# Four transformer layers with self- and cross-attention and mixture of experts

A Trainium2 kernel in raw Bass, and a series of changes to it. Each change is traced through the code, then its result is given.

Each engine runs its own program in one block, and counted semaphores are the only ordering between engines; `BASE` gives every layer the counts that earlier layers have left. An attention layer is software-pipelined: `body(p)` covers two batches in `L.steps` steps, with a prologue, a loop over p = 1 and 2, and an epilogue. TensorE writes scores into the two `SC` tensors, turned probabilities into `TP`, context into `CO` and projection rounds into `RD`. VectorE empties the rounds, finds the maxima and applies norms, ScalarE computes exponentials, and GpSimd stages the context and mask and computes the inverse deviations. Feed-forward layers work on chunks of 512 rows, and the expert layer adds one group's product at a time from `TP` into `X`, counted by `taken`.

## The inputs

The reference program's inputs, by name, type and shape:

~~~text
x: float32 [8, 256, 128]
ctx_1024: float32 [8, 64, 128]
mask_BxSxS2_bk0: bool [8, 256, 64]
L0_xattn_ln1_g: float32 [128]
L0_xattn_ln1_b: float32 [128]
L0_xattn_ln2_g: float32 [128]
L0_xattn_ln2_b: float32 [128]
L0_xattn_ln3_g: float32 [128]
L0_xattn_ln3_b: float32 [128]
L0_xattn_a1_wq: float32 [128, 128]
L0_xattn_a1_wk: float32 [128, 128]
L0_xattn_a1_wv: float32 [128, 128]
L0_xattn_a1_wo: float32 [128, 128]
L0_xattn_a1_bo: float32 [128]
L0_xattn_a2_wq: float32 [128, 128]
L0_xattn_a2_wk: float32 [128, 128]
L0_xattn_a2_wv: float32 [128, 128]
L0_xattn_a2_wo: float32 [128, 128]
L0_xattn_a2_bo: float32 [128]
L0_xattn_ff_w1: float32 [128, 1024]
L0_xattn_ff_b1: float32 [1024]
L0_xattn_ff_w2: float32 [512, 128]
L0_xattn_ff_b2: float32 [128]
L0_xattn_d_q1: float32 [1]
L0_xattn_d_k1: float32 [1]
L0_xattn_d_v1: float32 [1]
L0_xattn_d_w1: float32 [1]
L0_xattn_d_q2: float32 [1]
L0_xattn_d_k2: float32 [1]
L0_xattn_d_v2: float32 [1]
L0_xattn_d_w2: float32 [1]
L1_xattn_qn_w: float32 [128]
L1_xattn_qn_b: float32 [128]
L1_xattn_cn_w: float32 [128]
L1_xattn_cn_b: float32 [128]
L1_xattn_n2_w: float32 [128]
L1_xattn_n2_b: float32 [128]
L1_xattn_q_w: float32 [128, 128]
L1_xattn_kv_w: float32 [128, 256]
L1_xattn_proj_w: float32 [128, 128]
L1_xattn_proj_b: float32 [128]
L1_xattn_fc1_w: float32 [128, 512]
L1_xattn_fc1_b: float32 [512]
L1_xattn_fc2_w: float32 [512, 128]
L1_xattn_fc2_b: float32 [128]
L2_xattn_W_qkv: float32 [384, 128]
L2_xattn_b_qkv: float32 [384]
L2_xattn_W_o: float32 [128, 128]
L2_xattn_b_o: float32 [128]
L2_xattn_ln_gamma: float32 [128]
L2_xattn_ln_beta: float32 [128]
L3_xattn_sa_wq: float32 [128, 128]
L3_xattn_sa_bq: float32 [128]
L3_xattn_sa_wk: float32 [128, 128]
L3_xattn_sa_bk: float32 [128]
L3_xattn_sa_wv: float32 [128, 128]
L3_xattn_sa_bv: float32 [128]
L3_xattn_sa_wo: float32 [128, 128]
L3_xattn_sa_bo: float32 [128]
L3_xattn_ca_wq: float32 [128, 128]
L3_xattn_ca_bq: float32 [128]
L3_xattn_ca_wk: float32 [128, 128]
L3_xattn_ca_bk: float32 [128]
L3_xattn_ca_wv: float32 [128, 128]
L3_xattn_ca_bv: float32 [128]
L3_xattn_ca_wo: float32 [128, 128]
L3_xattn_ca_bo: float32 [128]
L3_xattn_ln1_g: float32 [128]
L3_xattn_ln1_b: float32 [128]
L3_xattn_ln2_g: float32 [128]
L3_xattn_ln2_b: float32 [128]
L3_xattn_ln3_g: float32 [128]
L3_xattn_ln3_b: float32 [128]
L3_xattn_router_w: float32 [128, 8]
L3_xattn_router_b: float32 [8]
L3_xattn_e_w1: float32 [8, 128, 512]
L3_xattn_e_b1: float32 [8, 512]
L3_xattn_e_w2: float32 [8, 512, 128]
L3_xattn_e_b2: float32 [8, 128]
~~~

## The kernel

This version passes the check below. Parts that the changes do not touch are left out, as marked.

~~~python
from collections import Counter
from contextlib import ExitStack
import numpy as np
import concourse.bass as bass
from concourse import mybir
F32 = mybir.dt.float32
BF16 = mybir.dt.bfloat16
F16 = mybir.dt.float16
U8 = mybir.dt.uint8
I8 = mybir.dt.int8
ALU = mybir.AluOpType
ACT = mybir.ActivationFunctionType
AX = mybir.AxisListType
P = 128
NBATCH = 8
SEQ = 256
CTX = 64
D = 128
H = 16
DH = D // H
QUADS = 4
EXPERTS = 8
FF = 512
EPS = 1e-5
SCALE = float(DH) ** -0.5
MASKED = -1e30
HALF = 1024.0
QMAX = 255.0
UNIT = 1024
CHUNK = 512
NCHUNK = NBATCH * SEQ // CHUNK
class Attention:
    LOOKAHEAD = {"Q": 1, "K": 1, "V": 1, "T": 2, "N": 2, "C": 1}
    def __init__(self, name, over_self, quant=False, causal=False, masked=False, norm="pre", bias=True):
        self.name, self.over_self, self.quant = name, over_self, quant
        self.causal, self.masked, self.norm, self.bias = causal, masked, norm, bias
        self.keys = SEQ if over_self else CTX
        self.heads = UNIT // self.keys
        self.per_batch = 2 * H // self.heads
        self.units = NBATCH * self.per_batch
        self.steps = 2 * self.per_batch
        q, k, gt = (("Q0", 0), ("Q1", 256)), (("K0", 0), ("K1", 256)), (("G", 0), ("T", 256))
        q2, k2, v, g, t_ = (("Q2", 0), ("Q3", 256)), (("K2", 0), ("K3", 256)), (("V", 0),), (("G", 0),), (("T", 0),)
        if over_self and quant:
            self.rounds = [[(("Q0", 0), ("K0", 256))], [], [], [g], [v], [], [t_], []]
        elif over_self:
            self.rounds = [[q], [q2], [k], [g], [k2], [v], [t_], []]
        elif quant:
            self.rounds = [[(("Q0", 0), ("K0", 256))], [v, gt]]
        else:
            self.rounds = [[q, q2], [(("K0", 0), ("V", 256)), gt]]
        self.norm_step = 4 if over_self else 0
        self.norm_end = 5 if over_self else 0
        self.first = -1 if over_self else -2
        self.last = 4
        self.lo, self.hi = 1, 3
        self.parts = {"Q": 1, "K": 2, "V": 1, "T": 0, "G": 0} if quant else {"Q": 0, "K": 1, "V": 0, "T": 0, "G": 0}
        self.table, n, m, s = {}, 0, 0, 0
        for p in range(self.first, self.last + 1):
            for t in range(self.steps):
                for j, items in enumerate(self.rounds[t % self.per_batch]):
                    kinds = [kind[0] for kind, _ in items if 0 <= self.batch(p, t, kind[0]) < NBATCH]
                    if kinds:
                        self.table[p, t, j] = (n, m, s)
                        n, m = n + 1, m + sum(self.parts[kind] for kind in kinds)
                        s += bool(set(kinds) & set("QK")) and not quant
        self.total = (n, m, s)
        a, b = self.table[self.lo, 0, 0], self.table[self.lo + 1, 0, 0]
        self.growth = tuple(y - x for x, y in zip(a, b))
        assert self.growth[0] % 2 == 0
    def batch(self, p, t, kind):
        if kind == "G":
            return 2 * p + (t - 3) // self.per_batch - 1
        if kind == "O":
            return 2 * p + (t - 2) // self.per_batch - 1
        ahead = 0 if kind == "V" and not self.over_self else self.LOOKAHEAD[kind]
        return 2 * p + t // self.per_batch + ahead
    def round(self, p, t, j):
        if isinstance(p, int):
            at = self.table.get((p, t, j))
            return at and (*at, at[0] % 2)
        at = self.table[self.lo, t, j]
        return (*(a + g * (p - self.lo) for a, g in zip(at, self.growth)), at[0] % 2)
    def rounds_before(self, p, t):
        if isinstance(p, int):
            return 1 + max((at[0] for key, at in self.table.items() if key < (p, t, 0)), default=-1)
        t = next(x for x in range(t, self.steps) if self.rounds[x % self.per_batch])
        return self.round(p, t, 0)[0]
    def batch_index(self, p, t):
        return 2 * p + t // self.per_batch
    def run(self, eng, emit):
        for p in range(self.first, self.lo):
            emit(p)
        with eng.Fori(self.lo, self.hi) as p:
            emit(p)
        for p in range(self.hi, self.last + 1):
            emit(p)
class FeedForward:
    def __init__(self, name, gated=False, norm="pre", experts=1):
        self.name, self.gated, self.norm, self.experts = name, gated, norm, experts
        self.tiles = FF // P * experts
        self.chain = 23 if experts > 1 else 0
LAYERS = [
# ... lines 104 to 113 left out
SQUARE = ["a1_q", "a1_k", "a1_v", "a1_o", "a2_q", "a2_k", "a2_v", "a2_o", "x1_v", "x1_o", "x2_v", "x2_o",
          "sa_v", "sa_o", "ca_v", "ca_o"]
STACKED = ["x1", "x2", "sa", "ca"]
COLUMNS = ["a1_g", "a1_b", "a2_g", "a2_b", "f0_g", "f0_b", "x1_g", "x1_b", "f1_g", "f1_b", "sa_g", "sa_b",
           "ca_g", "ca_b", "moe_g", "moe_b", "cn_g", "cn_b"]
ROWS = ["a1_o", "a2_o", "f0_o", "x1_o", "f1_o", "x2_o", "sa_o", "ca_o", "sa_g", "sa_b", "ca_g", "ca_b",
        "moe_g", "moe_b", "out_g", "out_b", "x2_v", "sa_v", "ca_v"]
POST = {"sa": "sa", "ca": "ca", "moe": "moe"}
STEPS = ["q1", "k1", "v1", "w1", "q2", "k2", "v2", "w2"]
def counts(layer):
    if isinstance(layer, FeedForward):
        n = NCHUNK * layer.tiles
        c = dict(bn=NBATCH, stats=NBATCH, eps_added=NBATCH, rstd=NBATCH, z=NBATCH, x_based=NBATCH,
                 chunk_turned=NCHUNK, chunk_hT=NCHUNK, up=n, act=n, down=NCHUNK * layer.experts,
                 taken=NCHUNK * layer.experts)
        if layer.norm == "post":
            c["x_scaled"] = NBATCH
        if layer.gated:
            c["gated"] = n
# ... lines 133 to 136 left out
    late = 0 if layer.quant else n // 2 if layer.causal else n
    c = dict(round_done=layer.total[0], round_free=layer.total[0], part=layer.total[1], hi_part=layer.total[2],
             bn=NBATCH, stats=NBATCH, eps_added=NBATCH, rstd=NBATCH, z=NBATCH, x_based=NBATCH,
             context_out=NBATCH, scored=n, maxed=n, exped=n, summed=n, normed=n, turned=n, late_turned=late,
             landed=n, late_landed=late, valued=n)
    if layer.norm == "post":
        c["x_scaled"] = NBATCH
    if layer.norm == "none":
        for name in ("bn", "stats", "eps_added"):
# ... lines 146 to 148 left out
    if not layer.over_self:
        c["staged"] = NBATCH
    return c
TOTAL, BASE = Counter(), []
for _layer in LAYERS:
    BASE.append(Counter(TOTAL))
    for _name, _count in counts(_layer).items():
        TOTAL[_name] += _count
SEMAPHORES = list(TOTAL)
def live(index, count=NBATCH):
    return not isinstance(index, int) or 0 <= index < count
def wait(eng, sem, value):
    if not isinstance(value, int) or value > 0:
        eng.wait_ge(sem, value)
def wait_apart(eng, sem, value, order):
    eng.wait_ge(sem, value)
    if not isinstance(value, int):
        eng.sem_inc(order, 1)
def build(nc, ins, out):
    with ExitStack() as ctx:
        def sb(name, shape, dtype=F32):
            return ctx.enter_context(nc.sbuf_tensor("sb_" + name, shape, dtype))
        def bank(name, cols=512):
            return ctx.enter_context(nc.psum_tensor("ps_" + name, [P, cols], F32))
        X = sb("X", [P, NBATCH, 2, D])
# ... lines 174 to 192 left out
        minus_half = sb("minus_half", [P, 2])
        ctxT = sb("ctxT", [P, NBATCH, CTX])
        ctx_rows = sb("ctx_rows", [P, 4, D])
        ctxN = sb("ctxN", [P, NBATCH, CTX])
        mask_u8 = sb("mask_u8", [P, NBATCH, 2, CTX], U8)
        mask_b = sb("mask_b", [P, NBATCH, 2, CTX], BF16)
        ff0_up = sb("ff0_up", [P, 2 * FF])
        ff0_down = sb("ff0_down", [P, FF // P, D])
# ... lines 201 to 213 left out
        hT = sb("hT", [P, 2, SEQ])
        ctx_in = sb("ctx_in", [P, 2, 2, CTX])
        mask_in = sb("mask_in", [P, 2, 2, CTX], BF16)
        hi_part = sb("hi_part", [P, 2, 512], F16)
        QS = sb("QS", [P, 2, QUADS, SEQ], F16)
        KS = sb("KS", [P, 2, 512], F16)
        q8 = sb("q8", [P, 2, 512], I8)
        KBD = sb("KBD", [P, 2, H * SEQ], F16)
# ... lines 222 to 230 left out
        E = sb("E", [P, 4, UNIT])
        E16 = sb("E16", [P, 4, UNIT], F16)
        PT = sb("PT", [P, 2, UNIT])
# ... lines 234 to 236 left out
        U = sb("U", [P, 2, CHUNK])
# ... lines 238 to 244 left out
        SC = [bank("scores0", UNIT), bank("scores1", UNIT)]
        TP = [bank("turned0"), bank("turned1")]
        CO = bank("context")
        RD = bank("rounds")
        S = {n: ctx.enter_context(nc.semaphore("s_" + n)) for n in SEMAPHORES}
        loaded = {n: ctx.enter_context(nc.semaphore("s_load_" + n)) for n in ("x", "a", "b", "c", "ff", "moe")}
        dve_order = ctx.enter_context(nc.semaphore("s_dve_order"))
        pool_order = ctx.enter_context(nc.semaphore("s_pool_order"))
        setup_v = ctx.enter_context(nc.semaphore("s_setup_v"))
        setup_p = ctx.enter_context(nc.semaphore("s_setup_p"))
        setup_t = ctx.enter_context(nc.semaphore("s_setup_t"))
        fin = {n: ctx.enter_context(nc.semaphore("s_fin_" + n))
               for n in ("bn", "stats", "eps", "rstd", "z", "scaled", "done", "stored")}
        def col(name):
            i = COLUMNS.index(name)
            return cols[:, i:i + 1]
        def row(name):
            return rows[:, ROWS.index(name), :]
        def w(name):
            return square[:, SQUARE.index(name), :]
        LOADS = {
            "x": [(X[:, :, :, :], ins["x"].rearrange("b (t p) d -> p b t d", p=P))],
            "a": [(cols[:, :], ins["cols"]), (rows[:, :, :].rearrange("p r d -> p (r d)"), ins["rows"].partition_broadcast(P)),
                  (steps[:, :], ins["steps"].partition_broadcast(P)), (ident[:, :], ins["ident"]),
                  (picks[:, :], ins["picks"]), (square[:, :, :], ins["square"])],
            "b": [(ctxT[:, :, :], ins["ctxT"]), (ctx_rows[:, :, :], ins["ctx_rows"]),
                  (causal_f[:, :], ins["causal"]), (mask_u8[:, :, :, :], ins["mask"]),
                  (stack_bias[:, :, :, :], ins["stack_bias"])],
            "c": [(stacked[:, :, :, :, :], ins["stacked"])],
# ... lines 274 to 281 left out
        N_LOADS = {k: 16 * len(v) for k, v in LOADS.items()}
        V_SETUP, P_SETUP, T_SETUP = 24, 10, 4
        block = ctx.enter_context(nc.Block())
        @block.sync
        def _(sp):
            for name in ("x", "a", "b", "c", "ff", "moe"):
                for dst, src in LOADS[name]:
                    sp.dma_start(dst, src).then_inc(loaded[name], 16)
            out_v = out.rearrange("b (t p) d -> p b t d", p=P)
            with sp.Fori(0, NBATCH // 2) as i:
                for u in range(2):
                    b = 2 * i + u
                    sp.wait_ge(fin["done"], b + 1)
                    sp.dma_start(out_v[:, b, :, :], final[:, u, :, :]).then_inc(fin["stored"], 16)
            sp.wait_ge(fin["stored"], 16 * NBATCH)
        @block.tensor
        def _(pe):
            def scores(L, B, p, t):
                n, u, b = L.steps * p + t, t % L.per_batch, t // L.per_batch % 2
                if not live(n, L.units):
                    return
                wait(pe, S["exped"], B["exped"] + n - 1)
                if u == 0:
                    wait(pe, S["round_free"], B["round_free"] + L.rounds_before(p, t))
                tile = slice(P * (u // 4), P * (u // 4) + P) if L.over_self else slice(P * u, P * u + P)
                dst = SC[t % 2]
                if L.over_self:
                    qp, kn = u // 4, P if L.causal and u // 4 == 0 else SEQ
                    q = QS[:, b, 0 if L.quant else u % 4, tile]
                    keys = KBD[:, b, :].rearrange("p (i g k) -> p i g k", i=QUADS, g=4)[:, u % 4]
                    view = dst[:, :].rearrange("p (g k) -> p g k", g=4)
                    for g in (0, 2):
                        last = pe.matmul(view[:, g:g + 2, 0:kn], q, keys[:, g:g + 2, 0:kn], start=True,
                                         stop=not L.causal, skip_group_check=L.causal)
                    if L.causal:
                        for g in (0, 2):
                            last = pe.matmul(view[:, g:g + 2, P * qp:P * qp + P], ident_b[:, :],
                                             causal_b[:, None, :].to_broadcast([P, 2, P]), start=False, stop=True,
                                             skip_group_check=True)
                elif L.quant:
                    for h in (0, 512):
                        last = pe.matmul(dst[:, h:h + 512], QS[:, b, 0, tile], KBD[:, b, h:h + 512],
                                         start=True, stop=True)
                else:
                    for i in range(QUADS):
# ... lines 327 to 329 left out
                    if L.masked:
                        for h in (0, 512):
                            last = pe.matmul(dst[:, h:h + 512].rearrange("p (h k) -> p h k", k=CTX), ident_b[:, :],
                                             mask_in[:, b, u, None, :].to_broadcast([P, 8, CTX]), start=False,
                                             stop=True, skip_group_check=True)
                last.then_inc(S["scored"], 1)
            def turn(L, B, p, t):
                n, u = L.steps * p + t - 2, (t - 2) % L.per_batch
                if not live(n, L.units):
                    return
# ... lines 340 to 360 left out
            def values(L, B, p, t):
                n, u, b = L.steps * p + t - 3, (t - 3) % L.per_batch, (t - 3) // L.per_batch % 2
                if not live(n, L.units):
                    return
# ... lines 365 to 389 left out
            def round_of(L, B, p, t, j):
                at = L.round(p, t, j)
                if at is None:
                    return
                wait(pe, S["round_free"], B["round_free"] + at[0])
                items = [x for x in L.rounds[t % L.per_batch][j] if live(L.batch(p, t, x[0][0]))]
                for kind, c in items:
                    batch, b = L.batch(p, t, kind[0]), L.batch(0, t, kind[0]) % 2
                    dst = RD[:, c:c + SEQ] if c + SEQ <= 512 else RD[:, c:512]
# ... lines 399 to 415 left out
                    elif kind[0] == "Q" or L.over_self:
                        weight = w(f"{L.name}_{kind[0].lower()}") if L.quant else \
                            stacked[:, STACKED.index(L.name), "QK".index(kind[0]), int(kind[1]), :]
                        last = pe.matmul(dst, weight, hT[:, b, :], start=True, stop=True)
                    else:
                        wait(pe, S["staged"], B["staged"] + batch + 1)
                        for i in range(1 if L.quant else QUADS):
                            weight = w(L.name + "_k") if L.quant else stacked[:, STACKED.index(L.name), 1, i, :]
                            last = pe.matmul(dst[:, CTX * i:CTX * i + CTX], weight, ctx_in[:, b, 0, :],
                                             start=True, stop=True)
                last.then_inc(S["round_done"], 1)
            def attention(L, B, after):
                for s in after:
                    wait(pe, S[s], B[s])
                def body(p):
                    for t in range(L.steps):
                        n_rounds = len(L.rounds[t % L.per_batch])
                        scores(L, B, p, t)
                        if n_rounds > 0:
                            round_of(L, B, p, t, 0)
                        turn(L, B, p, t)
                        if n_rounds > 1:
                            round_of(L, B, p, t, 1)
                        values(L, B, p, t)
# ... lines 440 to 444 left out
                def chunk_turn(c):
                    wait(pe, S["z"], B["z"] + 2 * c + 2)
                    wait(pe, S["chunk_hT"], B["chunk_hT"] + c)
                    for i in range(4):
                        last = pe.transpose(RD[:, P * i:P * i + P], z[:, i // 2, i % 2, :], ident[:, :])
                    last.then_inc(S["chunk_turned"], 1)
# ... lines 451 to 479 left out
                def router(c):
                    wait(pe, S["routed"], 3 * c)
                    for i in range(4):
                        last = pe.matmul(CO[:, EXPERTS * i:EXPERTS * i + EXPERTS],
                                         hT[:, i // 2, P * (i % 2):P * (i % 2) + P], router_w[:, :],
                                         start=True, stop=True)
                    last.then_inc(S["logits"], 1)
                def turn_combine(c):
                    wait(pe, S["routed"], 3 * c + 1)
                    for i in range(4):
                        last = pe.transpose(CO[0:EXPERTS, P * i:P * i + P], combine[:, i, :], ident[:, :])
                    last.then_inc(S["logits"], 1)
                def expert_bias(c):
                    wait(pe, S["routed"], 3 * c + 2)
                    for i in range(4):
                        last = pe.matmul(CO[:, P * i:P * i + P], combineT[:, P * i:P * i + P], moe_b2[:, :],
                                         start=True, stop=True)
                    last.then_inc(S["logits"], 1)
# ... lines 498 to 533 left out
        def _(act):
            def hi(L, B, p, t, j):
# ... lines 536 to 539 left out
                r, _, _, h = at
                act.wait_ge(S["round_done"], B["round_done"] + r + 1)
                for kind, c in items:
                    which, quad, layer = "QK".index(kind[0]), int(kind[1]), STACKED.index(L.name)
# ... lines 544 to 580 left out
            def land(L, B, p, t):
                n, u, ring = L.steps * p + t - 2, (t - 2) % L.per_batch, (t - 2) % 2
                if not live(n, L.units) or L.quant or not L.over_self:
                    return
                act.wait_ge(S["turned"], B["turned"] + n + 1)
                wait(act, S["valued"], B["valued"] + n - 1)
                act.activation(PT[:, ring, 0:512], TP[0][:, :], ACT.Copy).then_inc(S["landed"], 1)
                if not (L.causal and u < 4):
                    act.wait_ge(S["late_turned"], B["late_turned"] + late(L, p, t - 2) + 1)
                    act.activation(PT[:, ring, 512:1024], TP[1][:, :], ACT.Copy).then_inc(S["late_landed"], 1)
            def take_context(L, B, p, t):
                if (t - 2) % L.per_batch:
                    return
                batch, b = L.batch(p, t, "O"), L.batch(0, t, "O") % 2
                if not live(batch):
                    return
                act.wait_ge(S["valued"], B["valued"] + L.per_batch * (batch + 1))
                scale = 1.0 if not L.quant else out_scale[:, 0:1] if L.name == "a1" else out_scale[:, 1:2]
                act.activation(context[:, b, :], CO[:, SEQ * b:SEQ * b + SEQ], ACT.Copy, scale=scale)\
                   .then_inc(S["context_out"], 1)
            def attention(L, B):
                def body(p):
                    for t in range(L.steps):
                        exps(L, B, p, t)
                        land(L, B, p, t)
                        take_context(L, B, p, t)
                L.run(act, body)
# ... lines 608 to 633 left out
        def _(dve):
            def norm_stats(B, batch, b, name="bn", name2="stats", sems=S):
                for i in range(2):
                    last = dve.bn_stats(bn[:, b, i, :], X[:, batch, i, :])
                last.then_inc(sems[name], 1)
                wait_apart(dve, sems[name], B[name] + batch + 1, dve_order)
                for i in range(2):
                    last = dve.bn_aggr(mv[:, b, i, :], bn[:, b, i, :])
                last.then_inc(sems[name2], 1)
            def norm_apply(L, B, batch, b, sems=S, plain=False):
                wait(dve, sems["rstd"], B["rstd"] + batch + 1)
                for i in range(2):
                    if plain:
                        last = dve.tensor_copy(z[:, b, i, :], X[:, batch, i, :])
                    else:
                        last = dve.tensor_scalar(z[:, b, i, :], X[:, batch, i, :], mv[:, b, i, 0:1], rstd[:, b, i:i + 1],
                                                 ALU.subtract, ALU.mult)
                last.then_inc(sems["z"], 1)
            def maxima(L, B, p, t):
# ... lines 653 to 656 left out
                src = SC[t % 2][:, :].rearrange("p (h k) -> p h k", k=L.keys)[:, :, 0:kn]
                dve.wait_ge(S["scored"], B["scored"] + n + 1)
                if L.quant:
                    dve.tensor_reduce(neg_raw[:, ring, 0:L.heads], src, AX.X, ALU.max).then_inc(S["raw_max"], 1)
                    dve.wait_ge(S["raw_max"], B["raw_max"] + n + 1)
                    i = 0 if L.name == "a1" else 1
# ... lines 663 to 707 left out
            def round_of(L, B, p, t, j):
# ... lines 709 to 714 left out
                def part(ins):
                    done[0] += 1
                    ins.then_inc(S["part"], 1)
                    dve.wait_ge(S["part"], B["part"] + m + done[0])
                dve.wait_ge(S["round_done"], B["round_done"] + r + 1)
                if not L.quant and any(kind[0] in "QK" for kind, _ in items):
                    dve.wait_ge(S["hi_part"], B["hi_part"] + s + 1)
                for kind, c in items:
# ... lines 723 to 738 left out
                    else:
                        last = stack_item(L, kind, c, b, h, part)
                last.then_inc(S["round_free"], 1)
            def int_item(L, kind, c, b, h, part):
                i = STEPS.index(kind.lower() + L.name[1])
                nk = SEQ if kind == "Q" or L.over_self else CTX
                part(dve.tensor_scalar(q8[:, h, c:c + nk], RD[:, c:c + nk], inv_steps[:, i:i + 1], None, ALU.mult))
                if kind == "Q":
                    return dve.tensor_copy(QS[:, b, 0, :], q8[:, h, c:c + nk])
                part(dve.tensor_copy(KS[:, h, c:c + nk], q8[:, h, c:c + nk]))
                slots = self_slot if L.over_self else ctx_slot
                for slot in range(H):
                    last = dve.tensor_scalar(KBD[:, b, nk * slot:nk * slot + nk], KS[:, h, c:c + nk],
                                             slots[:, slot:slot + 1], None, ALU.mult)
                return last
            def stack_item(L, kind, c, b, h, part):
                which, quad, layer = "QK".index(kind[0]), int(kind[1]), STACKED.index(L.name)
                dst = KS[:, h, c:c + SEQ] if which else QS[:, b, quad, :]
                pieces = [(quad, 0, SEQ)] if L.over_self or which == 0 else [(i, CTX * i, CTX) for i in range(QUADS)]
                if not L.bias:
                    last = dve.tensor_tensor(dst, RD[:, c:c + SEQ], hi_part[:, h, c:c + SEQ], ALU.subtract)
# ... lines 760 to 776 left out
            def value_item(L, c0, b, h, part):
# ... lines 778 to 797 left out
                for i in range(4):
                    rows_, c = slice(CTX * (i % 2), CTX * (i % 2) + CTX), slice(DH * i, DH * i + DH)
                    if L.bias:
                        last = dve.tensor_tensor(dst[rows_, :, i // 2, c], src[rows_, :, c], bias[rows_, :, c], ALU.add)
# ... lines 802 to 804 left out
            def attention(L, B):
                wait(dve, S["round_free"], B["round_free"])
                wait(dve, S["taken"], B["taken"])
                def body(p):
                    for t in range(L.steps):
                        o = t % L.per_batch
                        batch, b = L.batch(p, t, "N"), L.batch(0, t, "N") % 2
# ... lines 812 to 814 left out
                        normalise(L, B, p, t)
                        n_rounds = len(L.rounds[t % L.per_batch])
                        if n_rounds > 0:
                            round_of(L, B, p, t, 0)
# ... lines 819 to 825 left out
            def chunk_hT(L, B, c):
                dve.wait_ge(S["chunk_turned"], B["chunk_turned"] + c + 1)
                dve.tensor_scalar(hT[:, :, :].rearrange("p a k -> p (a k)"), RD[:, :], col(L.name + "_g"),
                                  col(L.name + "_b"), ALU.mult, ALU.add).then_inc(S["chunk_hT"], 1)
            def feed_forward(L, B):
                wait(dve, S["round_free"], B["round_free"])
                wait(dve, S["taken"], B["taken"])
                def take(c, g):
                    group = L.experts * c + g
                    dve.wait_ge(S["down"], B["down"] + group + 1)
                    x = X[:, bass.ds(2 * c, 2), :, :].rearrange("p b t d -> p (b t d)") if not isinstance(c, int) \
                        else X[:, 2 * c:2 * c + 2, :, :].rearrange("p b t d -> p (b t d)")
                    if L.experts == 1:
                        dve.wait_ge(S["x_based"], B["x_based"] + 2 * c + 2)
                        last = dve.tensor_tensor(x, TP[0][:, :], x, ALU.add)
                    else:
                        if g == 0:
                            dve.wait_ge(S["x_based"], B["x_based"] + 2 * c + 2)
                        wait(dve, S["taken"], B["taken"] + group)
                        for i in range(4):
                            xi = x[:, P * i:P * i + P]
                            last = dve.scalar_tensor_tensor(xi, TP[g % 2][:, P * i:P * i + P],
                                                            combine[:, i, g:g + 1], xi, ALU.mult, ALU.add)
                    last.then_inc(S["taken"], 1)
                def gate(c, k):
                    n = L.tiles * c + k
                    dve.wait_ge(S["act"], B["act"] + n + 1)
                    dve.scalar_tensor_tensor(U[:, k % 2, :], SC[k % 2][:, 0:512], ff_bias[:, k:k + 1], act_g[:, k % 2, :],
                                             ALU.add, ALU.mult).then_inc(S["gated"], 1)
                def chunk(c, following):
                    if L.experts > 1:
                        routing(c)
                    for k in range(L.tiles):
                        if L.gated:
                            gate(c, k)
                        if following and k == 0:
                            for b in range(2):
                                norm_stats(B, 2 * c + 2 + b, b)
                        if following and k == 2:
                            for b in range(2):
                                wait(dve, S["x_based"], B["x_based"] + 2 * c + 1 + b)
                                norm_apply(L, B, 2 * c + 2 + b, b)
                        if L.experts > 1 and k % 4 == 3 and k < L.tiles - 1:
                            if k == 19:
                                dve.wait_ge(S["logits"], 3 * c + 2)
                                dve.tensor_copy(combineT[:, :], CO[0:EXPERTS, :]).then_inc(S["routed"], 1)
                            take(c, k // 4)
                            if k == 23:
                                dve.wait_ge(S["logits"], 3 * c + 3)
                                wait(dve, S["taken"], B["taken"] + L.experts * c + 6)
                                x = X[:, bass.ds(2 * c, 2), :, :] if not isinstance(c, int) else X[:, 2 * c:2 * c + 2, :, :]
                                x = x.rearrange("p b t d -> p (b t d)")
                                dve.tensor_tensor(x, CO[:, :], x, ALU.add).then_inc(S["routed"], 1)
                                dve.wait_ge(S["routed"], 3 * c + 3)
                    if following:
                        chunk_hT(L, B, c + 1)
                    take(c, L.experts - 1)
                def routing(c):
                    done = [0]
                    def link(ins):
                        done[0] += 1
                        ins.then_inc(S["chain"], 1)
                        dve.wait_ge(S["chain"], L.chain * c + done[0])
                    def v(i):
                        return route[:, i, :].rearrange("p (t e) -> p t e", e=EXPERTS)
                    def wide(i):
                        return route_s[:, i, :, None].to_broadcast([P, 4, EXPERTS])
                    TT, TR = dve.tensor_tensor, dve.tensor_reduce
                    dve.wait_ge(S["logits"], 3 * c + 1)
                    link(TT(v(0), CO[:, 0:4 * EXPERTS].rearrange("p (t e) -> p t e", e=EXPERTS),
                            router_b[:, None, :].to_broadcast([P, 4, EXPERTS]), ALU.add))
                    link(TR(route_s[:, 0, :], v(0), AX.X, ALU.max))
                    link(TT(v(1), v(0), wide(0), ALU.subtract))
                    assert done[0] == EXP1
# ... lines 900 to 904 left out
                    for k in range(2):
                        probs, top = v(3 if k == 0 else 7), route_s[:, 3 + 3 * k, :]
                        link(TR(top, probs, AX.X, ALU.max))
                        link(TT(v(4), probs, wide(3 + 3 * k), ALU.is_equal))
                        link(TT(v(5), v(4), ranks[:, :, :], ALU.mult))
                        link(TR(route_s[:, 7, :], v(5), AX.X, ALU.max))
                        link(TT(v(8 + k), ranks[:, :, :], wide(7), ALU.is_equal))
                        if k == 0:
# ... lines 913 to 933 left out
            def setup():
                n = [0]
                def link(ins):
                    n[0] += 1
                    ins.then_inc(setup_v, 1)
                    dve.wait_ge(setup_v, n[0])
# ... lines 940 to 947 left out
                link(dve.tensor_copy(ident_b[:, :], ident[:, :]))
                link(dve.reciprocal(inv_steps[:, :], steps[:, :]))
                pair = steps[:, :].rearrange("p (l s) -> p l s", l=2)
                link(dve.tensor_tensor(score_scale[:, :], pair[:, :, 0], pair[:, :, 1], ALU.mult))
                link(dve.tensor_scalar(neg_scale[:, :], score_scale[:, :], -SCALE, None, ALU.mult))
# ... lines 953 to 983 left out
            for i, L in enumerate(LAYERS):
                (attention if isinstance(L, Attention) else feed_forward)(L, BASE[i])
            dve.wait_ge(S["taken"], TOTAL["taken"])
            dve.wait_ge(S["x_based"], TOTAL["x_based"])
            def final_norm(i):
                for u in range(2):
                    norm_stats(Counter(), 2 * i + u, u, sems=fin)
                for u in range(2):
                    wait(dve, fin["scaled"], 2 * i + u - 1)
                    norm_apply(None, Counter(), 2 * i + u, u, sems=fin)
            final_norm(0)
            with dve.Fori(1, NBATCH // 2) as i:
                final_norm(i)
        @block.gpsimd
        def _(pool):
            def inverse_std(B, batch, b, stats="stats", eps="eps_added", sems=S):
                wait_apart(pool, sems[stats], B[stats] + batch + 1, pool_order)
                pool.tensor_scalar(veps[:, b, :], mv[:, b, :, 1], EPS, None, ALU.add).then_inc(sems[eps], 1)
                pool.wait_ge(sems[eps], B[eps] + batch + 1)
                pool.tensor_tensor(rstd[:, b, :], veps[:, b, :], minus_half[:, :], ALU.pow).then_inc(sems["rstd"], 1)
            def base(L, B, batch, b):
                wait_apart(pool, S["z"], B["z"] + batch + 1, pool_order)
                x = X[:, batch, :, :]
                if L.norm == "post":
                    pool.tensor_tensor(x, z[:, b, :, :], row(L.name + "_g")[:, None, :].to_broadcast([P, 2, D]),
                                       ALU.mult).then_inc(S["x_scaled"], 1)
                    wait_apart(pool, S["x_scaled"], B["x_scaled"] + batch + 1, pool_order)
                    name = L.name + "_b"
                else:
                    name = L.name + "_o"
                pool.tensor_tensor(x, x, row(name)[:, None, :].to_broadcast([P, 2, D]), ALU.add)\
                    .then_inc(S["x_based"], 1)
            def stage(L, B, p, t):
                if L.over_self or t % L.per_batch:
                    return
                batch, b = L.batch(p, t, "C"), L.batch(0, t, "C") % 2
                if not live(batch):
                    return
                wait(pool, S["round_done"], B["round_done"] + L.rounds_before(p, t))
                src = (ctxN if L.name == "x1" else ctxT)[:, batch, :]
                last = pool.tensor_copy(ctx_in[:, b, :, :], src[:, None, :].to_broadcast([P, 2, CTX]))
                if L.masked:
                    last = pool.tensor_copy(mask_in[:, b, :, :], mask_b[:, batch, :, :])
                last.then_inc(S["staged"], 1)
            def normalise(L, B, p, t):
                n, ring = L.steps * p + t - 1, (t - 1) % 4
                if not live(n, L.units) or L.over_self or L.quant:
                    return
                pool.wait_ge(S["summed"], B["summed"] + n + 1)
                e = E[:, ring, :].rearrange("p (h k) -> p h k", h=H)
                pool.tensor_tensor(e, e, inv_sum[:, ring, :, None].to_broadcast([P, H, CTX]), ALU.mult)\
                    .then_inc(S["normed"], 1)
            def attention(L, B):
                def body(p):
                    for t in range(L.steps):
                        o = t % L.per_batch
                        batch, b = L.batch(p, t, "N"), L.batch(0, t, "N") % 2
                        if o == L.norm_step and live(batch):
                            if L.norm == "none":
                                pool.sem_inc(S["rstd"], 1)
# ... lines 1044 to 1050 left out
            def feed_forward(L, B):
                with pool.Fori(0, NCHUNK) as c:
                    for b in range(2):
                        inverse_std(B, 2 * c + b, b)
                    for b in range(2):
                        base(L, B, 2 * c + b, b)
# ... lines 1057 to 1070 left out
            for i, L in enumerate(LAYERS):
                (attention if isinstance(L, Attention) else feed_forward)(L, BASE[i])
            def finish(i):
                for u in range(2):
# ... lines 1075 to 1085 left out
            finish(0)
            with pool.Fori(1, NBATCH // 2) as i:
                finish(i)
EXP1, EXP2 = 3, 18
def late(L, p, t):
    if not L.causal:
        return L.steps * p + t
    u = t % L.per_batch
    return (L.steps // 2) * p + (L.per_batch // 2) * (t // L.per_batch) + max(0, u - 4)
def kernel(**inputs):
    import concourse.bacc as bacc
    from concourse.bass_utils import run_bass_kernel_spmd
    a = {k: np.ascontiguousarray(v) for k, v in inputs.items()}
    def stack(weight, over_self):
        if over_self:
            parts = weight.reshape(-1, 4, QUADS, DH).transpose(0, 2, 1, 3).reshape(-1, QUADS, 32)
        else:
            parts = weight.reshape(-1, QUADS, 32)
        return np.tile(parts, (1, 1, 4))
    def bias_stack(bias, over_self):
        return stack(bias.reshape(1, D), over_self)[0].T
    L0, L1, L2, L3 = "L0_xattn_", "L1_xattn_", "L2_xattn_", "L3_xattn_"
    kv, qkv, bqkv = a[L1 + "kv_w"], a[L2 + "W_qkv"], a[L2 + "b_qkv"]
# ... lines 1109 to 1111 left out
    pairs = [(a[L1 + "q_w"], kv[:, :D], False), (qkv[:D].T, qkv[D:2 * D].T, False),
             (a[L3 + "sa_wq"], a[L3 + "sa_wk"], True), (a[L3 + "ca_wq"], a[L3 + "ca_wk"], False)]
    zero = np.zeros(D, np.float32)
    biases = [(zero, zero, False), (bqkv[:D], bqkv[D:2 * D], False),
              (a[L3 + "sa_bq"], a[L3 + "sa_bk"], True), (a[L3 + "ca_bq"], a[L3 + "ca_bk"], False)]
    vectors = {"a1_g": L0 + "ln1_g", "a1_b": L0 + "ln1_b", "a2_g": L0 + "ln2_g", "a2_b": L0 + "ln2_b",
# ... lines 1118 to 1123 left out
               "sa_v": L3 + "sa_bv", "ca_v": L3 + "ca_bv"}
    vec = {k: a[v] for k, v in vectors.items()}
    vec["x2_v"] = bqkv[2 * D:]
    p = np.arange(P)
    slots = np.arange(H)
    picks = np.concatenate([
        (p >= 64)[:, None], (p // 32 % 2 == 1)[:, None], (p % 32 // DH)[:, None] == np.arange(4)[None],
        (p // DH)[:, None] == (4 * (slots % 4) + slots // 4)[None], (p // DH)[:, None] == slots[None],
    ], axis=1).astype(np.float32)
    causal = np.where(p[None, :] > p[:, None], MASKED, 0.0).astype(np.float32)
    ranks = np.broadcast_to(EXPERTS - np.arange(EXPERTS, dtype=np.float32), (P, 4, EXPERTS))
    ctx = a["ctx_1024"]
    b1 = np.concatenate([a[L0 + "ff_b1"].reshape(8, P), a[L1 + "fc1_b"].reshape(4, P),
                         a[L3 + "e_b1"].reshape(4 * EXPERTS, P)])
    data = {
        "x": a["x"],
        "cols": np.stack([vec[c] for c in COLUMNS], axis=1),
        "rows": np.concatenate([vec[r] for r in ROWS]),
        "steps": np.concatenate([a[f"{L0}d_{s}"] for s in STEPS]),
        "ident": np.eye(P, dtype=np.float32), "picks": picks, "causal": causal, "ranks": ranks,
        "square": np.stack([square[s] for s in SQUARE], axis=1),
        "stacked": np.stack([np.stack([stack(q, s), stack(k, s)], axis=1) for q, k, s in pairs], axis=1),
        "stack_bias": np.stack([np.stack([bias_stack(q, s), bias_stack(k, s)], axis=1) for q, k, s in biases], axis=1),
        "ctxT": ctx.transpose(2, 0, 1), "ctx_rows": ctx.reshape(4, P, D).transpose(1, 0, 2),
        "mask": a["mask_BxSxS2_bk0"].reshape(NBATCH, 2, P, CTX).transpose(2, 0, 1, 3),
        "ff0_up": a[L0 + "ff_w1"], "ff0_down": a[L0 + "ff_w2"], "ff1_up": a[L1 + "fc1_w"], "ff1_down": a[L1 + "fc2_w"],
        "ff_bias": b1.T, "moe_up": a[L3 + "e_w1"], "moe_down": a[L3 + "e_w2"],
        "router_w": a[L3 + "router_w"], "router_b": a[L3 + "router_b"], "moe_b2": a[L3 + "e_b2"],
    }
    nc = bacc.Bacc("TRN2", target_bir_lowering=False, num_devices=1)
    arrays, ins = {}, {}
    for name, value in data.items():
        value = np.ascontiguousarray(value)
        arrays["in_" + name] = value
        ins[name] = nc.dram_tensor("in_" + name, value.shape, mybir.dt.from_np(value.dtype), kind="ExternalInput").ap()
    out = nc.dram_tensor("out_x", (NBATCH, SEQ, D), F32, kind="ExternalOutput").ap()
    build(nc, ins, out)
    return run_bass_kernel_spmd(nc, [arrays], core_ids=[0]).results[0]["out_x"]
~~~

## The check

Each version is built for the chip and then run in the instruction-level simulator with its race detector on. The run must end, and the outputs must be finite and agree with the reference within bounds. A version can fail by a data race (a PSUM bank conflict among them), a semaphore race, a deadlock, NaN or inf, wrong values, a read of memory that it has not written, or a refusal by the build. The simulator fills memory that was never written with NaN and refuses most reads of bytes that still belong to an earlier tile.

## Change 1, to the kernel above

This one passes the check and is taken as given; some later changes start from it.

~~~diff
--- before.py
+++ after.py
@@ -42,7 +42,7 @@
         q, k, gt = (("Q0", 0), ("Q1", 256)), (("K0", 0), ("K1", 256)), (("G", 0), ("T", 256))
         q2, k2, v, g, t_ = (("Q2", 0), ("Q3", 256)), (("K2", 0), ("K3", 256)), (("V", 0),), (("G", 0),), (("T", 0),)
         if over_self and quant:
-            self.rounds = [[(("Q0", 0), ("K0", 256))], [], [], [g], [v], [], [t_], []]
+            self.rounds = [[(("Q0", 0), ("K0", 256))], [], [v], [g], [], [], [t_], []]
         elif over_self:
             self.rounds = [[q], [q2], [k], [g], [k2], [v], [t_], []]
         elif quant:
@@ -1145,7 +1145,7 @@
         "stacked": np.stack([np.stack([stack(q, s), stack(k, s)], axis=1) for q, k, s in pairs], axis=1),
         "stack_bias": np.stack([np.stack([bias_stack(q, s), bias_stack(k, s)], axis=1) for q, k, s in biases], axis=1),
         "ctxT": ctx.transpose(2, 0, 1), "ctx_rows": ctx.reshape(4, P, D).transpose(1, 0, 2),
-        "mask": a["mask_BxSxS2_bk0"].reshape(NBATCH, 2, P, CTX).transpose(2, 0, 1, 3),
+        "mask": a["mask_BxSxS2_bk0"].view(np.uint8).reshape(NBATCH, 2, P, CTX).transpose(2, 0, 1, 3),
         "ff0_up": a[L0 + "ff_w1"], "ff0_down": a[L0 + "ff_w2"], "ff1_up": a[L1 + "fc1_w"], "ff1_down": a[L1 + "fc2_w"],
         "ff_bias": b1.T, "moe_up": a[L3 + "e_w1"], "moe_down": a[L3 + "e_w2"],
         "router_w": a[L3 + "router_w"], "router_b": a[L3 + "router_b"], "moe_b2": a[L3 + "e_b2"],
~~~

## Change 2, to the kernel above

~~~diff
--- before.py
+++ after.py
@@ -866,6 +866,7 @@
                                 wait(dve, S["x_based"], B["x_based"] + 2 * c + 1 + b)
                                 norm_apply(L, B, 2 * c + 2 + b, b)
                         if L.experts > 1 and k % 4 == 3 and k < L.tiles - 1:
+                            take(c, k // 4)
                             if k == 19:
                                 dve.wait_ge(S["logits"], 3 * c + 2)
                                 dve.tensor_copy(combineT[:, :], CO[0:EXPERTS, :]).then_inc(S["routed"], 1)
@@ -1145,7 +1146,7 @@
         "stacked": np.stack([np.stack([stack(q, s), stack(k, s)], axis=1) for q, k, s in pairs], axis=1),
         "stack_bias": np.stack([np.stack([bias_stack(q, s), bias_stack(k, s)], axis=1) for q, k, s in biases], axis=1),
         "ctxT": ctx.transpose(2, 0, 1), "ctx_rows": ctx.reshape(4, P, D).transpose(1, 0, 2),
-        "mask": a["mask_BxSxS2_bk0"].reshape(NBATCH, 2, P, CTX).transpose(2, 0, 1, 3),
+        "mask": a["mask_BxSxS2_bk0"].view(np.uint8).reshape(NBATCH, 2, P, CTX).transpose(2, 0, 1, 3),
         "ff0_up": a[L0 + "ff_w1"], "ff0_down": a[L0 + "ff_w2"], "ff1_up": a[L1 + "fc1_w"], "ff1_down": a[L1 + "fc2_w"],
         "ff_bias": b1.T, "moe_up": a[L3 + "e_w1"], "moe_down": a[L3 + "e_w2"],
         "router_w": a[L3 + "router_w"], "router_b": a[L3 + "router_b"], "moe_b2": a[L3 + "e_b2"],
~~~

The change adds a call `take(c, k // 4)` ahead of the `k == 19` test in the feed-forward `chunk`, and views the mask as `np.uint8`. Two things are to be checked: whether each expert group's product in `TP` is added into `X` exactly once, and whether the increments of `taken` per chunk match `counts` and every wait on that semaphore.

With 8 experts `L.tiles` is 32, so `k % 4 == 3 and k < L.tiles - 1` holds at k = 3, 7, ..., 27. At each of these steps `take(c, k // 4)` now runs twice, with `xi` as both addend and output. Groups 0 to 6 are added into `X` twice and group 7 once, which makes the values wrong.

A call is ordered behind earlier calls by `wait(dve, S["taken"], B["taken"] + group)`. In chunk 0 the first call for g = 0 passes at base + 0 and raises `taken` on its fourth instruction. The second call asks for base + 0 again, and its `down` and `x_based` thresholds are already met. Its read of `xi` at i = 0 has no semaphore behind the first call's write of those columns, so it is a data race on `X`. The 15 increments per chunk also exceed the 8 in `counts`.

The Trainium skill's VectorE page says one intervening operation removes such staleness, and three intervene here, so on a chip this read would likely not be stale; the double addition and the surplus counts in `taken` would remain. The race comes long before outputs are compared.

Verdict: it fails with a data race.

Result: the version failed with a data race.

~~~text
RaceCondition: Single-core race (core 0)
READ(sb_X) without proper synchronization with prior op WRITE(sb_X) which is DVE instruction #3099, but this READ is only synchronized with DVE instructions through #3094.
Prior Instruction I-13286 : DVE TensorScalarPtr out=[dt.float32@sb_X_set:R[DVE_tmp_13284][[2048, 128], [1, 128]]] in=[dt.float32@ps_turned0_set:[[512, 128], [1, 128]], dt.float32@sb_combine_set:[[32, 128], [1, 1]], dt.float32@sb_X_set:R[DVE_tmp_13284][[2048, 128], [1, 128]]] op0=AluOpType.mult reverse0=False op1=AluOpType.add reverse1=False apply_transpose=False is_tensor_scalar_addr=False is_scalar_tensor_tensor=True is_tensor_tensor_scan=False negate_second_output=False 
[cut]
~~~

## Change 3, on top of change 1

~~~diff
--- before.py
+++ after.py
@@ -42,7 +42,7 @@
         q, k, gt = (("Q0", 0), ("Q1", 256)), (("K0", 0), ("K1", 256)), (("G", 0), ("T", 256))
         q2, k2, v, g, t_ = (("Q2", 0), ("Q3", 256)), (("K2", 0), ("K3", 256)), (("V", 0),), (("G", 0),), (("T", 0),)
         if over_self and quant:
-            self.rounds = [[(("Q0", 0), ("K0", 256))], [], [v], [g], [], [], [t_], []]
+            self.rounds = [[(("Q0", 0), ("K0", 256))], [], [], [g], [v], [], [t_], []]
         elif over_self:
             self.rounds = [[q], [q2], [k], [g], [k2], [v], [t_], []]
         elif quant:
@@ -869,7 +869,6 @@
                             if k == 19:
                                 dve.wait_ge(S["logits"], 3 * c + 2)
                                 dve.tensor_copy(combineT[:, :], CO[0:EXPERTS, :]).then_inc(S["routed"], 1)
-                            take(c, k // 4)
                             if k == 23:
                                 dve.wait_ge(S["logits"], 3 * c + 3)
                                 wait(dve, S["taken"], B["taken"] + L.experts * c + 6)
@@ -1019,7 +1018,7 @@
                 batch, b = L.batch(p, t, "C"), L.batch(0, t, "C") % 2
                 if not live(batch):
                     return
-                wait(pool, S["round_done"], B["round_done"] + L.rounds_before(p, t))
+                wait(pool, S["scored"], B["scored"] + L.per_batch * (batch - 1))
                 src = (ctxN if L.name == "x1" else ctxT)[:, batch, :]
                 last = pool.tensor_copy(ctx_in[:, b, :, :], src[:, None, :].to_broadcast([P, 2, CTX]))
                 if L.masked:
~~~

The change returns the V round to step 4, removes `take(c, k // 4)` from `chunk`, and makes `stage` wait on `scored` instead of `round_done`. Two things are to be checked: whether every expert group's output is still added into `X` and counted in `taken`, and whether the new threshold covers every earlier read of the `ctx_in` and `mask_in` slot that `stage` overwrites.

Each `take` ends with `last.then_inc(S["taken"], 1)`. With the loop's call gone, `chunk` keeps `take(c, L.experts - 1)`, so groups 0 to 6 are not added into `X`. In chunk 0 TensorE would wait at group 2 for base + 1 in `taken`, a count that VectorE's missing calls should have raised: a deadlock. That fault lies in `moe`, in L3, so L0's attention is reached first.

In the quantised cross-attention `per_batch` is 2 and step 1 holds `[v, gt]`. At p = 3, t = 0 `stage` writes batch 7 into slot 1 of `ctx_in` once `scored` reaches base + 2 × 6 = base + 12. Slot 1 held batch 5, whose unit 11 gives the twelfth increment at p = 2, t = 3. In that step `scores` is issued first and `round_of(L, B, p, t, 0)` second, and this round projects V of batch 5 from the two copies in slot 1. The threshold covers `mask_in`, which `scores` reads, but stops just short of the V read. At this step the norm batch would be 8, which is not live, so GpSimd waits for no statistics either; its copy and that matmul are unordered, and `ctx_in` has a data race.

Verdict: it fails with a data race.

Result: the version failed with a data race.

~~~text
RaceCondition: Single-core race (core 0)
WRITE(sb_ctx_in) without proper synchronization with prior op READ(sb_ctx_in) which is PE instruction #1420, but this WRITE is only synchronized with PE instructions through #1419.
Prior Instruction I-1545 :  PE Matmult wait:S[s_staged]>=R[PE_tmp_1431] out=[dt.float32@ps_rounds_set:[[512, 128], [1, 128]]] in=[dt.float32@sb_square_set+768:[[2048, 128], [1, 128]], dt.float32@sb_ctx_in_set+128:[[256, 128], [1, 128]]] start_tensor_calc=True stop_tensor_calc=True tile_size=(128, 128) tile_position=(0, 0)  update:S[s_round_done]++1
Current Instruction I-13646 :  PL TensorCopy wait:S[s_scored]>=76 out=[dt.float32@sb_ctx_in_set+128:[[256, 128], [1, 128]]] in=[dt.float32@sb_ctxT_set+448:[[512, 128], [0, 2], [1, 64]]]  update:S[s_staged]++1
~~~

## Change 4, on top of change 1

~~~diff
--- before.py
+++ after.py
@@ -42,7 +42,7 @@
         q, k, gt = (("Q0", 0), ("Q1", 256)), (("K0", 0), ("K1", 256)), (("G", 0), ("T", 256))
         q2, k2, v, g, t_ = (("Q2", 0), ("Q3", 256)), (("K2", 0), ("K3", 256)), (("V", 0),), (("G", 0),), (("T", 0),)
         if over_self and quant:
-            self.rounds = [[(("Q0", 0), ("K0", 256))], [], [v], [g], [], [], [t_], []]
+            self.rounds = [[(("Q0", 0), ("K0", 256))], [], [], [g], [v], [], [t_], []]
         elif over_self:
             self.rounds = [[q], [q2], [k], [g], [k2], [v], [t_], []]
         elif quant:
~~~

The change moves the V round of the quantised self-attention layer from step 2 back to step 4, leaving the `np.uint8` view of the mask in place. Two things are to be checked: whether `value_item` writes a value slot only between its last read for the old batch and its first for the new, and whether the viewed mask still matches `mask_u8` in shape and dtype.

In this layer `per_batch` is 8, and `values` handles unit t - 3 with two slots by parity. The last unit of batch k-1 is read at step 2 of batch k. The V round at step 4 of batch k has lookahead 1 and fills the slot of batch k+1, which is the same slot. The Trainium skill's TensorE page states that matmuls complete in program order and that VectorE is strict FIFO, so this round's `round_done` follows the old reads, and VectorE waits for it before `value_item`. For the new reads, take p = 1: the rounds at steps 0, 3, 4 and 6 are numbers 11 to 14. At t = 8 `scores` waits for `round_free` at base + 15, which includes V, number 13. The first new `values` read comes at t = 11, after that wait. The slot is safe at both ends.

The mask reaches `mask_u8` from the sync queue, which does not cast, so the input has one byte per element. The view keeps 131072 elements, typed uint8, and the transpose gives (128, 8, 2, 64), the shape of `mask_u8`.

Verdict: it passes the check.

Result: the version passed the check.
